# A change to a kernel

A Trainium2 kernel in raw Bass. Each change is traced through the code before it is run; then its result is given, and at the end why.

## The inputs

From the reference program:

~~~python
kernel_name = 'mk_conv_seq_d2_conv_nchw128_r4_f4dc82'
~~~

The reference program's inputs, by name, type and shape:

~~~text
x: float32 [32, 32, 16, 16]
L0_conv_ln1_w: float32 [32]
L0_conv_ln2_w: float32 [32]
L0_conv_dw_w: float32 [16, 1, 3, 3]
L0_conv_dw_b: float32 [16]
L0_conv_qkvl_w: float32 [32, 16, 1, 1]
L0_conv_qkvl_b: float32 [32]
L0_conv_fc1_w: float32 [128, 32, 1, 1]
L0_conv_fc1_b: float32 [128]
L0_conv_pos_w: float32 [128, 1, 3, 3]
L0_conv_pos_b: float32 [128]
L0_conv_fc2_w: float32 [32, 128, 1, 1]
L0_conv_fc2_b: float32 [32]
L1_conv_Wq: float32 [32, 32]
L1_conv_bq: float32 [32]
L1_conv_Wk: float32 [32, 32]
L1_conv_bk: float32 [32]
L1_conv_Wv: float32 [32, 32]
L1_conv_bv: float32 [32]
~~~

## The kernel

This version passes the check below.

~~~python
from contextlib import ExitStack
import concourse.bass as bass
from concourse import mybir
ALU = mybir.AluOpType
ACT = mybir.ActivationFunctionType
F32 = mybir.dt.float32
AX_X = mybir.AxisListType.X
P = 128
C = 32
G = P // C
B = 32
SIDE = 16
NPIX = SIDE * SIDE
HALVES = 2
BH = B // G // HALVES
COLS = BH * NPIX
BANK = 512
NB = COLS // BANK
C2, C4 = C // 2, C // 4
HID = 128
ROW = SIDE + 1
PROWS = (SIDE + 2) * BH + 1
PADDED = PROWS * ROW
INNER = BH * ROW + 1
ROWS = SIDE * BH
PAIRS = BH // 2
CLASSES = 4
POOLED = NPIX // 4
UNITS = BH * G
TILES = HALVES * G
BATCH_ORDER = [0, 2, 1, 3]
LN_EPS = 1e-5
TAPS = [(dy, dx) for dy in (-1, 0, 1) for dx in (-1, 0, 1)]
CENTRE = 4
ATTN_TAP_ORDER = [4, 0, 1, 2, 3, 5, 6, 7, 8]
ATTN_PE_TAPS = 4
ATTN_DVE_TAPS = len(ATTN_TAP_ORDER) - ATTN_PE_TAPS
ATTN_STEPS = NB * ATTN_PE_TAPS
MLP_PE_TAPS = [2, 2, 2, 2, 3, 3, 3, 4]
def mlp_tap_order():
    order, tail = [], []
    for i in range(TILES):
        own = [(i, tap) for tap in range(MLP_PE_TAPS[i], 9)]
        lead = own[:len(own) // 2]
        for j in range(max(len(tail), len(lead))):
            order += tail[j:j + 1] + lead[j:j + 1]
        tail = own[len(own) // 2:]
    return order + tail
TAP_ORDER = mlp_tap_order()
TAPS_DONE = {at: n + 1 for n, at in enumerate(TAP_ORDER)}
DVE_AT = {"m1": TAPS_DONE[0, 8], "X0": TAPS_DONE[3, 8] + 4, "keys0": TAPS_DONE[3, 8] + 6,
          "values0": TAPS_DONE[3, 8] + 8}
TAPS_AFTER_UNIT = [0, 0, 1, 1, 1, 1, 1, 1, 1, 1, 1, 1, 0, 0, 0, 0]
CONV7_AT = (3, 6)
EXP_PARTS = [range(0, 3), range(3, 9), range(9, UNITS)]
AV_LAG = 9
def columns(sizes):
    at, out = 0, {}
    for name, n in sizes:
        out[name] = (at, at + n)
        at += n
    return out, at
FIRST_COLS, FIRST_N = columns([("centre", P), ("ident", P), ("mean", P), ("ln1_w", 1), ("ln2_w", 1)])
SECOND_COLS, SECOND_N = columns([
    ("attn_w", 9), ("attn_b", 1), ("qk_w", 2 * G * C4),
    ("qk_brow", 2 * G * C4), ("ones", P), ("pool", CLASSES * P), ("keep", P), ("is_v", 1),
    ("attn_taps", ATTN_PE_TAPS * P),
])
THIRD_COLS, THIRD_N = columns([
    ("fc1_w", G * HID), ("fc1_b", 1), ("mlp_taps", P * 9), ("pos_w", 9), ("pos_b", 1),
    ("fc2_w", C), ("fc2_b", 1), ("wq", P), ("wk", P), ("wv", P), ("bq", 1), ("bk", 1), ("bv", P),
    ("minus_own", G),
])
def build(nc, x_in, first_in, second_in, third_in, out):
    with ExitStack() as ctx:
        def sb(name, shape):
            return ctx.enter_context(nc.sbuf_tensor(name, shape, F32))
        def sem(name):
            return ctx.enter_context(nc.semaphore(name))
        def half_sems(name):
            return [sem(f"{name}{H}") for H in range(HALVES)]
        ps = ctx.enter_context(nc.psum_tensor("ps", [P, 8, BANK], F32))
        x = sb("x", [P, HALVES, COLS])
        first = sb("first", [P, FIRST_N])
        second = sb("second", [P, SECOND_N])
        third = sb("third", [P, THIRD_N])
        padded = sb("padded", [P, HALVES * (1 + G), PADDED])
        acc = sb("acc", [P, TILES, COLS])
        eps_col = sb("eps_col", [P, 1])
        qk_tok = sb("qk_tok", [P, HALVES, PAIRS * CLASSES * 2 * G * C4])
        kf = sb("kf", [P, HALVES, PAIRS, P])
        qf = sb("qf", [P, HALVES, PAIRS, G * C4])
        att = sb("att", [P, HALVES, BH, C4])
        att_max = sb("att_max", [P, HALVES, BH])
        att_sum = sb("att_sum", [P, HALVES, BH])
        att_inv = sb("att_inv", [P, HALVES, BH])
        att_blocks = sb("att_blocks", [P, HALVES, BH, P])
        mix_w = sb("mix_w", [P, HALVES, BH, P])
        res1 = sb("res1", [P, HALVES, COLS])
        skip = sb("skip", [P, HALVES, COLS])
        m = sb("m", [P, HALVES, COLS])
        X = sb("X", [P, HALVES, COLS])
        v_tok = sb("v_tok", [P, HALVES * BH, 2, G, C])
        prob = sb("prob", [P, 2, G, 2, NPIX])
        k_bias = sb("k_bias", [P, G])
        smin = sb("smin", [P, HALVES * UNITS, 2])
        psum_row = sb("psum_row", [P, HALVES * BH, 2, G])
        inv_row = sb("inv_row", [P, HALVES * BH, 2, G])
        y_out = sb("y_out", [P, HALVES * BH, NPIX])
        def attn_acc(H):
            return acc[:, G * H, :]
        def squares(H):
            return acc[:, G * H + 1, :]
        def rstd(H):
            return acc[:, G * H + 2, :]
        def norm_parity(H):
            return acc[:, G * H + 3, :].rearrange("p (k n) -> p k n", k=CLASSES)
        def k_split(H):
            lo = HALVES + G * H
            return padded[:, lo:lo + G, :].rearrange("p n c -> p (n c)")[:, 0:G * COLS].rearrange(
                "p (g c) -> p g c", g=G)
        def c1(name):
            return first[:, FIRST_COLS[name][0]:FIRST_COLS[name][1]]
        def c2(name):
            return second[:, SECOND_COLS[name][0]:SECOND_COLS[name][1]]
        def c3(name):
            return third[:, THIRD_COLS[name][0]:THIRD_COLS[name][1]]
        def big(H):
            return ps[:, 4 * H:4 * H + NB, :]
        def conv_banks(H):
            return ps[:, 4 * H + NB:4 * H + 2 * NB, :]
        def small(H, which):
            return ps[:, 4 * H + NB + which, :]
        def flat(banks):
            return banks.rearrange("p n c -> p (n c)")
        def tap_view(buf, tap, bank=None):
            dy, dx = TAPS[tap]
            off = INNER + dy * BH * ROW + dx
            n = ROWS if bank is None else ROWS // NB
            off += 0 if bank is None else bank * n * ROW
            return padded[:, buf, off:off + n * ROW].rearrange("p (r s) -> p r s", s=ROW)[:, :, 0:SIDE]
        def rows(ap):
            return ap.rearrange("p (r s) -> p r s", s=SIDE)
        def by_batch(ap):
            return ap.rearrange("p (y b s) -> p b y s", b=BH, s=SIDE)
        def score_bank(H, u):
            return u % 3 if H == 0 else (4, 5, 6, 0, 1, 2)[u % 6]
        SCORES_AHEAD = (3, 6)
        def av_bank(H, b):
            return 3 if H == 0 else (7, 3)[b % 2]
        x_loaded = half_sems("x_loaded")
        first_loaded, second_loaded, third_loaded = sem("first_loaded"), sem("second_loaded"), sem("third_loaded")
        eps_set, attn_border_zeroed, kf_zeroed, blocks_zeroed, mlp_border_zeroed = (
            sem("eps_set"), sem("attn_border_zeroed"), sem("kf_zeroed"), sem("blocks_zeroed"),
            sem("mlp_border_zeroed"))
        centred, squared, var_ready, log_ready, rstd_ready, normed = (
            half_sems("centred"), half_sems("squared"), half_sems("var_ready"), half_sems("log_ready"),
            half_sems("rstd_ready"), half_sems("normed"))
        parity_split, qk_proj, qk_gelu, k_pooled, q_pooled, q_scaled = (
            half_sems("parity_split"), half_sems("qk_proj"), half_sems("qk_gelu"), half_sems("k_pooled"),
            half_sems("q_pooled"), half_sems("q_scaled"))
        att_scores, att_exp_in, att_exp, att_placed, att_turned, mix_ready = (
            half_sems("att_scores"), half_sems("att_exp_in"), half_sems("att_exp"), half_sems("att_placed"),
            half_sems("att_turned"), half_sems("mix_ready"))
        attn_conv_pe, attn_gelu, mixed, res1_ready = (
            half_sems("attn_conv_pe"), half_sems("attn_gelu"), half_sems("mixed"), half_sems("res1_ready"))
        attn_sum, skip_ready = half_sems("attn_sum"), half_sems("skip_ready")
        fc1_done, hid_gelu, conv_pe, conv_sum, conv_gelu = (
            sem("fc1_done"), sem("hid_gelu"), sem("conv_pe"), sem("conv_sum"), sem("conv_gelu"))
        fc2_done, X_ready = half_sems("fc2_done"), half_sems("X_ready")
        q_proj, q_ready, k_proj, k_low_ready, k_ready, v_proj, v_ready = (
            half_sems("q_proj"), half_sems("q_ready"), half_sems("k_proj"), half_sems("k_low_ready"),
            half_sems("k_ready"), half_sems("v_proj"), half_sems("v_ready"))
        k_bias_ready = sem("k_bias_ready")
        scores_done, min_ready, exp_done, v_scaled, av_done, y_ready, stored = (
            sem("scores_done"), sem("min_ready"), sem("exp_done"), sem("v_scaled"), sem("av_done"),
            sem("y_ready"), sem("stored"))
        dve_chain = sem("dve_chain")
        block = ctx.enter_context(nc.Block())
        @block.sync
        def _(sp):
            for H in range(HALVES):
                sp.dma_start(x[:, H, :], x_in[:, H * COLS:(H + 1) * COLS]).then_inc(x_loaded[H], 16)
            sp.dma_start(second[:, :], second_in).then_inc(second_loaded, 16)
            sp.dma_start(third[:, :], third_in).then_inc(third_loaded, 16)
            for beta in range(HALVES * BH):
                sp.wait_ge(y_ready, beta + 1)
                sp.dma_start(out[:, beta * NPIX:(beta + 1) * NPIX], y_out[:, beta, :]).then_inc(stored, 16)
            sp.wait_ge(stored, 16 * HALVES * BH)
        @block.gpsimd
        def _(pool):
            def zero_border(lo, hi, zeroed):
                tiles = padded[:, lo:hi, :]
                last_rows = (PROWS - 1 - BH) * ROW
                pool.memset(tiles[:, :, 0:BH * ROW], 0.0).then_inc(zeroed, 1)
                pool.memset(tiles[:, :, last_rows:PADDED], 0.0).then_inc(zeroed, 1)
                pool.memset(tiles[:, :, BH * ROW:last_rows].rearrange("p n (r s) -> p n r s", s=ROW)[:, :, :, 0:1],
                            0.0).then_inc(zeroed, 1)
            pool.memset(eps_col[:, :], LN_EPS).then_inc(eps_set, 1)
            zero_border(0, HALVES, attn_border_zeroed)
            pool.memset(kf[:, :, :, :], 0.0).then_inc(kf_zeroed, 1)
            pool.memset(att_blocks[:, :, :, :], 0.0).then_inc(blocks_zeroed, 1)
            zero_border(HALVES, HALVES + TILES, mlp_border_zeroed)
            pool.wait_ge(third_loaded, 16)
            for H in range(HALVES):
                pool.wait_ge(res1_ready[H], 1)
                pool.tensor_scalar(skip[:, H, :].rearrange("p (b y s) -> p b y s", b=BH, s=SIDE),
                                   by_batch(res1[:, H, :]), c3("fc2_b"), None, ALU.add).then_inc(skip_ready[H], 1)
        @block.tensor
        def _(pe):
            def centre(ln, H, src):
                for n in range(NB):
                    last = pe.matmul(big(H)[:, n, :], c1("centre"), src[:, H, n * BANK:(n + 1) * BANK],
                                     start=True, stop=True)
                last.then_inc(centred[H], 1)
            def variance(ln, H):
                pe.wait_ge(squared[H], ln + 1)
                for n in range(NB):
                    last = pe.matmul(big(H)[:, n, :], c1("mean"), squares(H)[:, n * BANK:(n + 1) * BANK],
                                     start=True, stop=True)
                last.then_inc(var_ready[H], 1)
            def qk(H):
                pe.wait_ge(parity_split[H], 1)
                pe.matmul(small(H, 0), c2("ones")[0:1, :],
                          c2("qk_brow")[0:1, :].unsqueeze(1).to_broadcast([1, PAIRS * CLASSES, 2 * G * C4]),
                          start=True, stop=False)
                for pair in range(PAIRS):
                    for cl in range(CLASSES):
                        at = (pair * CLASSES + cl) * 2 * G * C4
                        last = pe.matmul(small(H, 0)[:, at:at + 2 * G * C4],
                                         norm_parity(H)[:, cl, pair * P:(pair + 1) * P],
                                         c2("qk_w"), start=False, stop=(pair, cl) == (PAIRS - 1, CLASSES - 1))
                last.then_inc(qk_proj[H], 1)
            def attn_conv(H, first_step, last_step):
                pe.wait_ge(normed[H], 1)
                for step in range(first_step, last_step):
                    n, i = step // ATTN_PE_TAPS, step % ATTN_PE_TAPS
                    last = pe.matmul(big(H)[:, n, :], c2("attn_taps")[:, i * P:(i + 1) * P],
                                     tap_view(H, ATTN_TAP_ORDER[i], n), start=i == 0, stop=i == ATTN_PE_TAPS - 1)
                if last_step == ATTN_STEPS:
                    last.then_inc(attn_conv_pe[H], 1)
            def pool_queries(H):
                pe.wait_ge(qk_gelu[H], 1)
                q_cols = qk_tok[:, H, :].rearrange("p (a k w d) -> p a k w d", a=PAIRS, k=CLASSES, w=2)
                for cl in range(CLASSES):
                    last = pe.matmul(small(H, 1)[:, 64:64 + PAIRS * G * C4], c2("pool")[:, cl * P:(cl + 1) * P],
                                     q_cols[:, :, cl, 0, :], start=cl == 0, stop=cl == CLASSES - 1)
                last.then_inc(q_pooled[H], 1)
            def channel_scores(H):
                pe.wait_ge(k_pooled[H], 1)
                pe.wait_ge(q_scaled[H], 1)
                for b in BATCH_ORDER:
                    pair, half = b // 2, b % 2
                    lo = POOLED * half
                    last = pe.matmul(small(H, half)[:, 128 + pair * G * C4:128 + (pair + 1) * G * C4],
                                     kf[lo:lo + POOLED, H, pair, :], qf[lo:lo + POOLED, H, pair, :],
                                     start=True, stop=True)
                last.then_inc(att_scores[H], 1)
            def turn(H):
                pe.wait_ge(att_placed[H], 1)
                for b in range(BH):
                    last = pe.transpose(small(H, 0)[:, b * P:(b + 1) * P], att_blocks[:, H, b, :], c1("ident"))
                last.then_inc(att_turned[H], 1)
            def mix(H):
                pe.wait_ge(mix_ready[H], 1)
                pe.wait_ge(attn_gelu[H], 1)
                for s, b in enumerate(BATCH_ORDER):
                    at = b * NPIX
                    last = pe.matmul(big(H)[:, at // BANK, at % BANK:at % BANK + NPIX], mix_w[:, H, s, :],
                                     by_batch(attn_acc(H))[:, b, :, :], start=True, stop=True)
                last.then_inc(mixed[H], 1)
            def centre2(H):
                pe.wait_ge(res1_ready[H], 1)
                centre(1, H, res1)
            def fc1(i):
                H, g = i // G, i % G
                if g == 0:
                    pe.wait_ge(normed[H], 2)
                else:
                    pe.wait_ge(hid_gelu, i)
                w = c3("fc1_w")[:, g * HID:(g + 1) * HID]
                for n in range(NB):
                    last = pe.matmul(big(H)[:, n, :], w, m[:, H, n * BANK:(n + 1) * BANK], start=True, stop=True)
                last.then_inc(fc1_done, 1)
            def conv(i, banks=range(NB)):
                H, g = i // G, i % G
                pe.wait_ge(hid_gelu, i + 1)
                if g >= 1:
                    pe.wait_ge(conv_sum, TAPS_DONE[i - 1, MLP_PE_TAPS[i - 1]])
                for n in banks:
                    for tap in range(MLP_PE_TAPS[i]):
                        last = pe.matmul(conv_banks(H)[:, n, :], c3("mlp_taps")[:, tap * P:(tap + 1) * P],
                                         tap_view(HALVES + i, tap, n), start=tap == 0,
                                         stop=tap == MLP_PE_TAPS[i] - 1)
                if banks[-1] == NB - 1:
                    last.then_inc(conv_pe, 1)
            def fc2(H):
                pe.wait_ge(conv_gelu, G * (H + 1))
                for n in range(NB):
                    for part in range(2):
                        for g in range(G):
                            i = G * H + g
                            h = padded[:, HALVES + i, INNER:INNER + ROWS * ROW].rearrange(
                                "p (y b s) -> p b y s", b=BH, s=ROW)[:, :, :, 0:SIDE]
                            rhs = (h, by_batch(acc[:, i, :]))[part][:, 2 * n:2 * n + 2, :, :]
                            last = pe.matmul(big(H)[C * g:C * (g + 1), n, :], c3("fc2_w"), rhs,
                                             start=part == 0, stop=part == 1)
                last.then_inc(fc2_done[H], 1)
            def channel_proj(name, done, H, banks):
                for n in range(NB):
                    last = pe.matmul(banks[:, n, :], c3(name), X[:, H, n * BANK:(n + 1) * BANK],
                                     start=True, stop=True)
                last.then_inc(done[H], 1)
            def queries_and_keys(H):
                pe.wait_ge(X_ready[H], 1)
                channel_proj("wq", q_proj, H, big(H))
                channel_proj("wk", k_proj, H, conv_banks(H))
            def values(H):
                if H == 0:
                    pe.wait_ge(q_ready[0], 1)
                else:
                    pe.wait_ge(exp_done, UNITS)
                for b in range(BH):
                    for jt in range(2):
                        at = (2 * b + jt) * P
                        last = pe.matmul(ps[:, at // BANK, at % BANK:at % BANK + P],
                                         X[:, H, at:at + P], c3("wv"),
                                         start=True, stop=True)
                last.then_inc(v_proj[H], 1)
            def scores(H, u):
                b, g = u // G, u % G
                ahead = SCORES_AHEAD[H]
                if u == 0:
                    pe.wait_ge(q_ready[H], 1)
                    pe.wait_ge(k_ready[H], 1)
                    if H == 0:
                        pe.wait_ge(v_ready[0], 1)
                if H == 1 and u == 3:
                    pe.wait_ge(v_ready[1], 1)
                if u >= ahead:
                    pe.wait_ge(exp_done, UNITS * H + u - ahead + 1)
                for jt in range(2):
                    at = b * NPIX + jt * P
                    last = pe.matmul(ps[:, score_bank(H, u), jt * NPIX:(jt + 1) * NPIX],
                                     k_split(H)[:, g, at:at + P], m[:, H, b * NPIX:(b + 1) * NPIX],
                                     start=True, stop=True)
                last.then_inc(scores_done, 1)
            def weighted_values(H, b):
                beta = BH * H + b
                pe.wait_ge(v_scaled, beta + 1)
                if beta > 0 and (H, b) != (1, 0):
                    pe.wait_ge(y_ready, beta if H == 0 else max(BH, beta - 1))
                for jt in range(2):
                    for g in range(G):
                        last = pe.matmul(ps[C * g:C * (g + 1), av_bank(H, b), 0:NPIX], v_tok[:, beta, jt, g, :],
                                         prob[:, beta % 2, g, jt, :], start=jt == 0, stop=jt == 1)
                last.then_inc(av_done, 1)
            pe.wait_ge(first_loaded, 16)
            for H in range(HALVES):
                pe.wait_ge(x_loaded[H], 16)
                centre(0, H, x)
                variance(0, H)
            pe.wait_ge(second_loaded, 16)
            pe.wait_ge(attn_border_zeroed, 3)
            attn_conv(0, 0, 2)
            qk(0)
            attn_conv(0, 2, 4)
            pool_queries(0)
            attn_conv(0, 4, 5)
            pe.wait_ge(kf_zeroed, 1)
            channel_scores(0)
            attn_conv(0, 5, ATTN_STEPS)
            qk(1)
            pe.wait_ge(blocks_zeroed, 1)
            turn(0)
            attn_conv(1, 0, 2)
            pool_queries(1)
            attn_conv(1, 2, 3)
            mix(0)
            attn_conv(1, 3, 6)
            channel_scores(1)
            centre2(0)
            attn_conv(1, 6, ATTN_STEPS)
            variance(1, 0)
            turn(1)
            pe.wait_ge(third_loaded, 16)
            pe.wait_ge(mlp_border_zeroed, 3)
            mix(1)
            fc1(0)
            centre2(1)
            conv(0)
            variance(1, 1)
            fc1(1)
            fc1(2)
            conv(1)
            fc1(3)
            conv(2)
            fc1(4)
            conv(3)
            fc1(5)
            conv(4)
            fc1(6)
            conv(5)
            fc2(0)
            queries_and_keys(0)
            conv(6, range(0, 1))
            values(0)
            conv(6, range(1, NB))
            fc1(7)
            for u in range(UNITS):
                scores(0, u)
                if u == CONV7_AT[0]:
                    conv(7, range(0, 1))
                if u == CONV7_AT[1]:
                    conv(7, range(1, NB))
                if u >= 6 and u % G == 2:
                    weighted_values(0, (u - 6) // G)
            weighted_values(0, BH - 1)
            fc2(1)
            queries_and_keys(1)
            values(1)
            for u in range(UNITS):
                scores(1, u)
                if u >= AV_LAG and (u - AV_LAG) % G == 0:
                    weighted_values(1, (u - AV_LAG) // G)
            for b in range((UNITS - 1 - AV_LAG) // G + 1, BH):
                weighted_values(1, b)
        @block.scalar
        def _(act):
            def square(ln, H):
                act.wait_ge(centred[H], ln + 1)
                act.activation(squares(H), flat(big(H)), ACT.Square).then_inc(squared[H], 1)
            def inverse_root(ln, H):
                act.wait_ge(var_ready[H], ln + 1)
                act.activation(rstd(H), flat(big(H)), ACT.Ln, bias=eps_col[:, :]).then_inc(log_ready[H], 1)
                act.wait_ge(log_ready[H], ln + 1)
                act.activation(rstd(H), rstd(H), ACT.Exp, scale=-0.5).then_inc(rstd_ready[H], 1)
            def split_parities(H):
                act.wait_ge(normed[H], 1)
                whole = padded[:, H, INNER:INNER + ROWS * ROW].rearrange("p (y b s) -> p b y s", b=BH, s=ROW)
                for cl in range(CLASSES):
                    last = act.activation(
                        norm_parity(H)[:, cl, :].rearrange("p (b i j) -> p b i j", b=BH, j=SIDE // 2),
                        whole[:, :, cl // 2::2, cl % 2:SIDE:2], ACT.Copy)
                last.then_inc(parity_split[H], 1)
            def qk_act(H):
                act.wait_ge(qk_proj[H], 1)
                act.activation(qk_tok[:, H, :], small(H, 0), ACT.Gelu).then_inc(qk_gelu[H], 1)
            def scale_queries(H):
                act.wait_ge(q_pooled[H], 1)
                act.activation(qf[:, H, :, :].rearrange("p a d -> p (a d)"),
                               small(H, 1)[:, 64:64 + PAIRS * G * C4], ACT.Copy, scale=1.0 / 9.0
                               ).then_inc(q_scaled[H], 1)
            def channel_exp(H):
                act.wait_ge(att_exp_in[H], 1)
                act.activation(att[:, H, :, :], att[:, H, :, :], ACT.Exp).then_inc(att_exp[H], 1)
            def attn_act(H):
                act.wait_ge(second_loaded, 16)
                act.wait_ge(attn_sum[H], ATTN_DVE_TAPS + 1)
                act.activation(attn_acc(H), attn_acc(H), ACT.Gelu, bias=c2("attn_b")).then_inc(attn_gelu[H], 1)
            def hidden(i):
                act.wait_ge(fc1_done, i + 1)
                act.activation(tap_view(HALVES + i, CENTRE), rows(flat(big(i // G))),
                               ACT.Gelu, bias=c3("fc1_b")).then_inc(hid_gelu, 1)
            def conv_act(i):
                act.wait_ge(conv_sum, TAPS_DONE[i, 8])
                act.activation(acc[:, i, :], acc[:, i, :], ACT.Gelu, bias=c3("pos_b")).then_inc(conv_gelu, 1)
            def queries(H):
                act.wait_ge(q_proj[H], 1)
                act.activation(m[:, H, :], flat(big(H)), ACT.Identity, bias=c3("bq")).then_inc(q_ready[H], 1)
            def high_keys(H):
                act.wait_ge(k_bias_ready, 1)
                act.wait_ge(k_low_ready[H], 1)
                for g in range(2, G):
                    last = act.activation(k_split(H)[:, g, :], flat(conv_banks(H)),
                                          ACT.Identity, scale=c3("minus_own")[:, g:g + 1], bias=k_bias[:, g:g + 1])
                last.then_inc(k_ready[H], 1)
            def pixel_exp(H, units):
                for u in units:
                    b, g = u // G, u % G
                    beta, unit = BH * H + b, UNITS * H + u
                    act.wait_ge(min_ready, unit + 1)
                    if g == 0 and beta >= 2:
                        act.wait_ge(av_done, beta - 1)
                    for jt in range(2):
                        last = act.activation(prob[:, beta % 2, g, jt, :],
                                              ps[:, score_bank(H, u), jt * NPIX:(jt + 1) * NPIX],
                                              ACT.Exp, scale=-1.0, bias=smin[:, unit, jt:jt + 1],
                                              accum_out=psum_row[:, beta, jt, g:g + 1])
                    last.then_inc(exp_done, 1)
            act.dma_start(first[:, :], first_in).then_inc(first_loaded, 16)
            act.preload_act_table_set("natural_log_exp_and_others")
            act.wait_ge(eps_set, 1)
            square(0, 0)
            inverse_root(0, 0)
            square(0, 1)
            split_parities(0)
            inverse_root(0, 1)
            split_parities(1)
            act.preload_act_table_set("gelu_and_others")
            qk_act(0)
            scale_queries(0)
            act.preload_act_table_set("natural_log_exp_and_others")
            channel_exp(0)
            act.preload_act_table_set("gelu_and_others")
            qk_act(1)
            attn_act(0)
            scale_queries(1)
            act.preload_act_table_set("natural_log_exp_and_others")
            channel_exp(1)
            square(1, 0)
            inverse_root(1, 0)
            act.preload_act_table_set("gelu_and_others")
            attn_act(1)
            act.wait_ge(third_loaded, 16)
            hidden(0)
            square(1, 1)
            act.preload_act_table_set("natural_log_exp_and_others")
            inverse_root(1, 1)
            act.preload_act_table_set("gelu_and_others")
            hidden(1)
            hidden(2)
            conv_act(0)
            hidden(3)
            hidden(4)
            conv_act(1)
            hidden(5)
            conv_act(2)
            hidden(6)
            conv_act(3)
            queries(0)
            high_keys(0)
            hidden(7)
            for i, units in enumerate(EXP_PARTS):
                conv_act(G + i)
                act.preload_act_table_set("natural_log_exp_and_others")
                pixel_exp(0, units)
                act.preload_act_table_set("gelu_and_others")
            conv_act(TILES - 1)
            act.preload_act_table_set("natural_log_exp_and_others")
            queries(1)
            high_keys(1)
            pixel_exp(1, range(UNITS))
        @block.vector
        def _(dve):
            count = [0]
            def link(ins):
                count[0] += 1
                ins.then_inc(dve_chain, 1)
                dve.wait_ge(dve_chain, count[0])
            def attn_taps(H, js):
                for j in js:
                    tap = ATTN_TAP_ORDER[ATTN_PE_TAPS + j]
                    w = c2("attn_w")[:, tap:tap + 1]
                    if j == 0:
                        dve.wait_ge(normed[H], 1)
                        dve.tensor_scalar(rows(attn_acc(H)), tap_view(H, tap), w, None, ALU.mult
                                          ).then_inc(attn_sum[H], 1)
                    else:
                        dve.wait_ge(attn_sum[H], j)
                        dve.scalar_tensor_tensor(out=rows(attn_acc(H)), in0=tap_view(H, tap), scalar=w,
                                                 in1=rows(attn_acc(H)), op0=ALU.mult, op1=ALU.add
                                                 ).then_inc(attn_sum[H], 1)
            def add_pe_taps(H):
                dve.wait_ge(attn_conv_pe[H], 1)
                dve.wait_ge(attn_sum[H], ATTN_DVE_TAPS)
                dve.tensor_tensor(attn_acc(H), attn_acc(H), flat(big(H)), ALU.add).then_inc(attn_sum[H], 1)
            def pool_keys(H):
                dve.wait_ge(qk_gelu[H], 1)
                k_cols = qk_tok[:, H, :].rearrange("p (a k w g d) -> p a w g d k", a=PAIRS, k=CLASSES, w=2, g=G)
                for pair in range(PAIRS):
                    ins = dve.tensor_reduce(
                        kf[:, H, pair, :].rearrange("p (g s) -> p g s", g=G)[:, :, C - C4:C],
                        k_cols[:, pair, 1, :, :, :], AX_X, ALU.max)
                ins.then_inc(k_pooled[H], 1)
            def softmax_in(H):
                dve.wait_ge(att_scores[H], 1)
                blocks = conv_banks(H)[:, :, 128:128 + PAIRS * G * C4].rearrange(
                    "p h (a g d) -> p h a g d", a=PAIRS, g=G)
                for g in range(G):
                    ins = dve.tensor_copy(
                        att[C * g:C * (g + 1), H, :, :].rearrange("p (h a) d -> p h a d", h=2),
                        blocks[C * g:C * (g + 1), :, :, g, :])
                link(ins)
                link(dve.tensor_reduce(att_max[:, H, :], att[:, H, :, :], AX_X, ALU.max))
                dve.tensor_tensor(att[:, H, :, :], att[:, H, :, :],
                                  att_max[:, H, :].unsqueeze(2).to_broadcast([P, BH, C4]), ALU.subtract
                                  ).then_inc(att_exp_in[H], 1)
            def softmax_out(H):
                dve.wait_ge(att_exp[H], 1)
                link(dve.tensor_reduce(att_sum[:, H, :], att[:, H, :, :], AX_X, ALU.add))
                link(dve.reciprocal(att_inv[:, H, :], att_sum[:, H, :]))
                link(dve.tensor_scalar(att_inv[:, H, :], att_inv[:, H, :], c2("is_v"), None, ALU.mult))
                for g in range(G):
                    sl = slice(C * g, C * (g + 1))
                    ins = dve.tensor_tensor(att_blocks[sl, H, :, C * (g + 1) - C4:C * (g + 1)], att[sl, H, :, :],
                                            att_inv[sl, H, :].unsqueeze(2).to_broadcast([C, BH, C4]), ALU.mult)
                ins.then_inc(att_placed[H], 1)
            def mix_weights(H):
                dve.wait_ge(att_turned[H], 1)
                dve.tensor_tensor(mix_w[:, H, :, :], small(H, 0).rearrange("p (b c) -> p b c", b=BH),
                                  c2("keep").unsqueeze(1).to_broadcast([P, BH, P]), ALU.add
                                  ).then_inc(mix_ready[H], 1)
            def residual(H):
                dve.wait_ge(mixed[H], 1)
                dve.tensor_tensor(by_batch(res1[:, H, :]),
                                  big(H).rearrange("p n (b y s) -> p (n b) y s", y=SIDE, s=SIDE),
                                  by_batch(x[:, H, :]), ALU.add).then_inc(res1_ready[H], 1)
            def normalise(H):
                dve.wait_ge(rstd_ready[H], 2)
                dve.wait_ge(res1_ready[H], 1)
                dve.scalar_tensor_tensor(out=m[:, H, :], in0=res1[:, H, :], scalar=c1("ln2_w"),
                                         in1=rstd(H), op0=ALU.mult, op1=ALU.mult).then_inc(normed[H], 1)
            def conv_taps(first_step, last_step):
                for i, tap in TAP_ORDER[first_step:last_step]:
                    if tap == MLP_PE_TAPS[i]:
                        dve.wait_ge(conv_pe, i + 1)
                        so_far = flat(conv_banks(i // G))
                    else:
                        dve.wait_ge(conv_sum, TAPS_DONE[i, tap - 1])
                        so_far = acc[:, i, :]
                    dve.scalar_tensor_tensor(out=rows(acc[:, i, :]), in0=tap_view(HALVES + i, tap),
                                             scalar=c3("pos_w")[:, tap:tap + 1], in1=rows(so_far),
                                             op0=ALU.mult, op1=ALU.add).then_inc(conv_sum, 1)
            def finish_block(H):
                dve.wait_ge(fc2_done[H], 1)
                dve.wait_ge(skip_ready[H], 1)
                dve.tensor_tensor(X[:, H, :], flat(big(H)), skip[:, H, :], ALU.add).then_inc(X_ready[H], 1)
            def keys(H):
                dve.wait_ge(k_proj[H], 1)
                for g in range(2):
                    ins = dve.tensor_scalar(k_split(H)[:, g, :], flat(conv_banks(H)),
                                            c3("bk"), c3("minus_own")[:, g:g + 1], ALU.add, ALU.mult)
                ins.then_inc(k_low_ready[H], 1)
            def values(H):
                dve.wait_ge(v_proj[H], 1)
                dve.tensor_tensor(v_tok[:, H * BH:(H + 1) * BH, :, :, :].rearrange("p b j g c -> p (b j) (g c)"),
                                  ps[:, 0:NB, :].rearrange("p n (t c) -> p (n t) c", c=P),
                                  c3("bv").unsqueeze(1).to_broadcast([P, 2 * BH, P]), ALU.add
                                  ).then_inc(v_ready[H], 1)
            def minima(H, u):
                unit = UNITS * H + u
                dve.wait_ge(scores_done, unit + 1)
                dve.tensor_reduce(smin[:, unit, :],
                                  ps[:, score_bank(H, u), :].rearrange("p (t i) -> p t i", t=2),
                                  AX_X, ALU.min).then_inc(min_ready, 1)
            def scale_values(H, b):
                beta = BH * H + b
                dve.wait_ge(exp_done, G * (beta + 1))
                dve.wait_ge(v_ready[H], 1)
                link(dve.reciprocal(inv_row[:, beta, :, :], psum_row[:, beta, :, :]))
                v = v_tok[:, beta, :, :, :].rearrange("p j g c -> p (j g) c")
                dve.tensor_tensor(v, v, inv_row[:, beta, :, :].rearrange("p j g -> p (j g)").unsqueeze(2)
                                  .to_broadcast([P, 2 * G, C]), ALU.mult).then_inc(v_scaled, 1)
            def finish(H, b):
                beta = BH * H + b
                dve.wait_ge(av_done, beta + 1)
                dve.tensor_tensor(y_out[:, beta, :], ps[:, av_bank(H, b), 0:NPIX],
                                  X[:, H, b * NPIX:(b + 1) * NPIX], ALU.add).then_inc(y_ready, 1)
            def normalise_input(H):
                dve.wait_ge(x_loaded[H], 16)
                dve.wait_ge(first_loaded, 16)
                dve.wait_ge(rstd_ready[H], 1)
                dve.scalar_tensor_tensor(out=tap_view(H, CENTRE), in0=rows(x[:, H, :]), scalar=c1("ln1_w"),
                                         in1=rows(rstd(H)), op0=ALU.mult, op1=ALU.mult
                                         ).then_inc(normed[H], 1)
            normalise_input(0)
            dve.wait_ge(second_loaded, 16)
            dve.wait_ge(attn_border_zeroed, 3)
            attn_taps(0, range(0, 2))
            normalise_input(1)
            attn_taps(0, range(2, ATTN_DVE_TAPS))
            dve.wait_ge(kf_zeroed, 1)
            pool_keys(0)
            attn_taps(1, range(0, 1))
            softmax_in(0)
            attn_taps(1, range(1, 2))
            dve.wait_ge(blocks_zeroed, 1)
            softmax_out(0)
            attn_taps(1, range(2, 3))
            mix_weights(0)
            add_pe_taps(0)
            pool_keys(1)
            attn_taps(1, range(3, ATTN_DVE_TAPS))
            residual(0)
            softmax_in(1)
            softmax_out(1)
            add_pe_taps(1)
            mix_weights(1)
            normalise(0)
            residual(1)
            dve.wait_ge(third_loaded, 16)
            dve.wait_ge(mlp_border_zeroed, 3)
            dve.tensor_scalar(k_bias[:, :], c3("minus_own"), c3("bk"), None, ALU.mult).then_inc(k_bias_ready, 1)
            conv_taps(0, DVE_AT["m1"])
            normalise(1)
            conv_taps(DVE_AT["m1"], DVE_AT["X0"])
            finish_block(0)
            conv_taps(DVE_AT["X0"], DVE_AT["keys0"])
            keys(0)
            conv_taps(DVE_AT["keys0"], DVE_AT["values0"])
            values(0)
            at = DVE_AT["values0"]
            for u in range(UNITS):
                minima(0, u)
                if u >= 5 and u % G == 1:
                    scale_values(0, u // G - 1)
                if u >= 8 and u % G == 0:
                    finish(0, u // G - 2)
                conv_taps(at, at + TAPS_AFTER_UNIT[u])
                at += TAPS_AFTER_UNIT[u]
            conv_taps(at, at + 2)
            at += 2
            scale_values(0, BH - 1)
            finish(0, BH - 2)
            conv_taps(at, len(TAP_ORDER))
            finish(0, BH - 1)
            finish_block(1)
            keys(1)
            values(1)
            for u in range(UNITS):
                minima(1, u)
                if u >= 6 and u % G == 2:
                    scale_values(1, (u - 6) // G)
                if u >= 11 and u % G == 3:
                    finish(1, (u - 11) // G)
            scale_values(1, BH - 1)
            finish(1, BH - 2)
            finish(1, BH - 1)
def kernel(x, L0_conv_ln1_w, L0_conv_ln2_w, L0_conv_dw_w, L0_conv_dw_b, L0_conv_qkvl_w, L0_conv_qkvl_b,
           L0_conv_fc1_w, L0_conv_fc1_b, L0_conv_pos_w, L0_conv_pos_b, L0_conv_fc2_w, L0_conv_fc2_b,
           L1_conv_Wq, L1_conv_bq, L1_conv_Wk, L1_conv_bk, L1_conv_Wv, L1_conv_bv):
    import numpy as np
    import concourse.bacc as bacc
    from concourse.bass_utils import run_bass_kernel_spmd
    f = np.float32
    def arr(a):
        return np.asarray(a)
    def tiled(a):
        return np.tile(arr(a).reshape(-1, 1), (G, 1))
    def blocks(w):
        w = arr(w)
        out = np.zeros((P, P), f)
        for g in range(G):
            out[C * g:C * (g + 1), C * g:C * (g + 1)] = w
        return out
    def diagonal(v):
        out = np.zeros((len(v), len(v)), f)
        out[np.arange(len(v)), np.arange(len(v))] = v
        return out
    slot = np.arange(P) % C
    centre = blocks(np.eye(C, dtype=f) - f(1) / f(C))
    ident = np.eye(P, dtype=f)
    mean = blocks(np.full((C, C), f(1) / f(C)))
    side2 = SIDE // 2
    pool = np.zeros((P, CLASSES, P), f)
    for cl in range(CLASSES):
        for half in range(2):
            for i in range(side2):
                for j in range(side2):
                    for a in ((i,) if cl // 2 == 0 else (i - 1, i)):
                        for b in ((j,) if cl % 2 == 0 else (j - 1, j)):
                            if a >= 0 and b >= 0:
                                pool[half * POOLED + a * side2 + b, cl, half * POOLED + i * side2 + j] = 1
    keep = diagonal((slot < C - C4).astype(f))
    is_v = (slot >= C - C4).astype(f).reshape(P, 1)
    minus_own = np.where(np.arange(P)[:, None] // C == np.arange(G)[None, :], f(-1), f(0)).astype(f)
    ones = np.zeros((P, P), f)
    ones[0] = 1
    dw = arr(L0_conv_dw_w).reshape(C2, 9)
    wall = arr(L0_conv_qkvl_w).reshape(4, C4, C2)
    ball = arr(L0_conv_qkvl_b).reshape(4, C4)
    taps = []
    for tap in ATTN_TAP_ORDER[:ATTN_PE_TAPS]:
        w = np.zeros((C, C), f)
        w[:C2, :C2] = diagonal(dw[:, tap])
        if tap == CENTRE:
            w[C2:, C2:C2 + C4] = wall[3].T
            w[C2:, C2 + C4:] = wall[2].T
        taps.append(blocks(w))
    attn_w = np.zeros((C, 9), f)
    attn_w[:C2] = dw
    attn_b = np.concatenate([arr(L0_conv_dw_b), ball[3], ball[2]])
    qk_w = np.zeros((P, 2, G, C4), f)
    qk_brow = np.zeros((P, 2, G, C4), f)
    for g in range(G):
        for which in range(2):
            qk_w[C * g + C2:C * (g + 1), which, g] = wall[which].T
            qk_brow[0, which, g] = ball[which]
    fc1 = arr(L0_conv_fc1_w).reshape(HID, C).T
    fc1_w = np.zeros((P, G, HID), f)
    for g in range(G):
        fc1_w[C * g:C * (g + 1), g] = fc1
    pos = arr(L0_conv_pos_w).reshape(HID, 9)
    def side_by_side(cols, n, **parts):
        out = np.zeros((P, n), f)
        for name, (a, b) in cols.items():
            out[:, a:b] = parts[name].reshape(P, b - a)
        return out
    first = side_by_side(FIRST_COLS, FIRST_N, centre=centre, ident=ident, mean=mean,
                         ln1_w=tiled(L0_conv_ln1_w), ln2_w=tiled(L0_conv_ln2_w))
    second = side_by_side(SECOND_COLS, SECOND_N, attn_taps=np.concatenate(taps, 1), attn_w=np.tile(attn_w, (G, 1)),
                          attn_b=tiled(attn_b), qk_w=qk_w, qk_brow=qk_brow, ones=ones, pool=pool, keep=keep,
                          is_v=is_v)
    third = side_by_side(THIRD_COLS, THIRD_N, fc1_w=fc1_w, fc1_b=arr(L0_conv_fc1_b),
                         mlp_taps=np.concatenate([diagonal(pos[:, t]) for t in range(9)], 1), pos_w=pos,
                         pos_b=arr(L0_conv_pos_b), fc2_w=arr(L0_conv_fc2_w).reshape(C, HID).T,
                         fc2_b=tiled(L0_conv_fc2_b), wq=blocks(arr(L1_conv_Wq).T), wk=blocks(arr(L1_conv_Wk).T),
                         wv=blocks(arr(L1_conv_Wv).T), bq=tiled(L1_conv_bq), bk=tiled(L1_conv_bk),
                         bv=np.broadcast_to(np.tile(arr(L1_conv_bv), G), (P, P)),
                         minus_own=minus_own)
    xs = arr(x).reshape(G, HALVES, BH, C, SIDE, SIDE).transpose(0, 3, 1, 4, 2, 5).reshape(P, HALVES * COLS)
    nc = bacc.Bacc("TRN2", target_bir_lowering=False, num_devices=1)
    arrays = {"x_in": np.ascontiguousarray(xs), "first_in": first, "second_in": second, "third_in": third}
    args = [nc.dram_tensor(n, a.shape, F32, kind="ExternalInput").ap() for n, a in arrays.items()]
    args.append(nc.dram_tensor("y", (P, HALVES * COLS), F32, kind="ExternalOutput").ap())
    build(nc, *args)
    r = run_bass_kernel_spmd(nc, [arrays], core_ids=[0])
    y = np.asarray(r.results[0]["y"]).reshape(G, C, HALVES, BH, SIDE, SIDE)
    return y.transpose(0, 2, 3, 1, 4, 5).reshape(B, C, SIDE, SIDE)
~~~

## The check

Each version is built for the chip and then run in the instruction-level simulator with its race detector on. The run must end, and the outputs must be finite and agree with the reference within bounds. A version can fail by a data race, a semaphore race, a deadlock, NaN or inf, wrong values, a read of memory that it has not written, or a refusal by the build. The simulator fills memory that was never written with NaN and refuses most reads of bytes that still belong to an earlier tile. The race detector takes semaphore waits and drains, with what follows from them, as order. Queue order serves between TensorE's matmuls and transposes, except in the row-tile case below; on another engine it does not order a compute instruction's write after an earlier compute instruction's read, whatever the distance. It also counts as data races, when nothing orders them, two engines on one PSUM bank and 32-partition quadrant, reads included; two matmuls from different row tiles of one tiling mode into one bank and quadrant; and two Pool instructions in which different Q7 cores both read or both write the same 16 partitions, the cores being counted from each operand's start partition. A wait on an engine's compute instruction covers its earlier compute instructions. Most reads of SBUF or PSUM bytes last written under another tensor's name are refused, padding included.

## Change 1, to the kernel above

~~~diff
--- before.py
+++ after.py
@@ -36,7 +36,7 @@
 ATTN_PE_TAPS = 4
 ATTN_DVE_TAPS = len(ATTN_TAP_ORDER) - ATTN_PE_TAPS
 ATTN_STEPS = NB * ATTN_PE_TAPS
-MLP_PE_TAPS = [2, 2, 2, 2, 3, 3, 3, 4]
+MLP_PE_TAPS = [1, 1, 2, 2, 3, 3, 3, 5]
 def mlp_tap_order():
     order, tail = [], []
     for i in range(TILES):
~~~

### Trace

1. There is one hunk. `MLP_PE_TAPS` goes from [2,2,2,2,3,3,3,4] to [1,1,2,2,3,3,3,5]. It feeds `TAP_ORDER`, `TAPS_DONE`, `DVE_AT`, the loops and waits of `conv(i)`, the PSUM-reading tap in `conv_taps`, and `conv_act` thresholds. It touches conv banks 2,3 and 6,7, `acc`, `conv_sum` and `conv_pe`. No shape changes.

2. The order is rebuilt by hand, written tile:tap. Own counts are 8,8,7,7,6,6,6,4, total 52 (formerly 51).
Steps 1-4: 0:1..0:4.
Steps 5-12: 0:5,1:1,0:6,1:2,0:7,1:3,0:8,1:4.
Steps 13-19: 1:5,2:2,1:6,2:3,1:7,2:4,1:8.
Steps 20-26: 2:5,3:2,...,2:8.
Steps 27-33: 3:5,4:3,...,3:8.
Steps 34-39: 4:6,5:3,4:7,5:4,4:8,5:5.
Steps 40-45: 5:6,6:3,5:7,6:4,5:8,6:5.
Steps 46-50: 6:6,7:5,6:7,7:6,6:8.
Steps 51-52: 7:7,7:8.
Last taps by tile fall at 11,19,26,33,38,44,50,52.

3. Is every tap added exactly once? `for tap in range(MLP_PE_TAPS[i])` covers 0..n-1 on TensorE, and `range(MLP_PE_TAPS[i], 9)` covers the rest on VectorE. Tile 0 has one matmul per bank with start and stop both true, which overwrites. Tile 7 has five, with start at tap 0 and stop at tap 4. `mlp_taps` holds `P * 9` columns, so tap 4 is in range. The sum is complete.

4. Does each accumulating VectorE step order its read of `acc`? Tile 0 tap 1 takes `tap == MLP_PE_TAPS[i]`, waits `conv_pe` 1 and reads banks 2,3. Tap 2 waits `conv_sum` 1. 1:2 at step 8 waits 6. 7:5 waits `conv_pe` 8 and 7:6 waits 47. Each wait names an earlier step, so the read-after-write hazard is closed by semaphore rather than by queue order.

5. Can TensorE overwrite conv banks still being read? `conv(i)` waits `TAPS_DONE[i - 1, MLP_PE_TAPS[i - 1]]`: conv(1) waits 1, conv(2) waits 6, conv(3) waits 14, conv(5) waits 28, conv(6) waits 35, conv(7) waits 41. Each is the previous tile's only PSUM-reading tap. Bank conflicts are ruled out there.

6. Early deadlock question: `m1` = 11, so `normalise(1)` follows 1:3, which needs `conv_pe` 2. conv(1) comes after fc1(2), which waits `hid_gelu` 2. hidden(1) follows `inverse_root(1, 1)`, fed by variance(1,1), and none of these needs `normed[1]` 2. The first user of that is fc1(4), later in TensorE order. No cycle arises.

7. Middle: hidden(3) follows conv_act(0), threshold 11. Step 14 needs conv(2), which needs hid_gelu 3 and step 6, with fc1(3) ahead of it needing hid_gelu 3. Step 21 needs conv(3), hence hidden(3). Step 28 needs conv(4), after fc1(5), which waits hid_gelu 5; hidden(4) precedes conv_act(1). Step 35 needs conv(5) and hid_gelu 6, where hidden(5) waits 19. All advance.

8. `X0` = 37, `keys0` = 39, `values0` = 41. finish_block(0) needs fc2(0), whose conv_gelu 4 needs step 33. Step 41 (6:3) needs all of conv(6), whose waits are step 35 and hid_gelu 7; the interposed TensorE values(0) waits only q_ready. VectorE `values(0)` comes after, and conv(7)'s threshold 41 is met.

9. Does `keys(0)` overwrite padded tiles still read? It waits `k_proj[0]`, behind fc2(0) and conv_gelu 4, behind step 33. The chain covers all tile 0-3 tap reads. keys(1) is likewise behind conv_gelu 8 and step 52.

10. Unit loop: `at` starts at 41, and after unit u in 2..11 it is 40+u. Exp unit 3 sits behind conv_act(5), threshold 44, met after u=4. `scale_values(0, 0)` at u=5 needs exp_done 4, so it is satisfied. Step 47 (7:5) runs after u=7 and needs conv(7), finished after scores(0,6), which needs exp_done 4. Exp unit 9 is behind threshold 50, met after u=10. scores(0,12) first needs exp_done 10, while minima(11) needs only exp_done 9. The loop drains.

11. Tail: `at` = 51 and `conv_taps(at, at + 2)` slices 51:53, giving only step 52. Then `at` = 53 and the final slice is empty. Could a tap be skipped or repeated? The slices 0:11, 11:37, 37:39, 39:41, 41:51, 51:53 and 53:52 cover 52 entries once. conv_act(7) at 52 is released before scale_values(0,3).

12. Are `acc` tiles reused too early? 1:1 at step 6 overwrites `squares(0)`, read by variance(1,0), which is behind rstd_ready. 2:2 at step 14 overwrites `rstd(0)`, whose reader normalise(0) is covered by normed, fc1 and `conv_pe`. `rstd(1)` is overwritten at step 41, behind fc1(4)'s normed wait and conv_pe 7.

13. Every derived threshold moves with the list, and the literal schedules still meet it. The riskiest access is conv(7) overwriting banks 6,7 after 6:3, closed by its `conv_sum` wait at 41. The forecast is a pass.

Verdict before the run: it passes the check (chance of passing: 96 in 100).

### Result

The version passed the check.

## Why change 1 passed

A near version deadlocked:

~~~text
DeadlockException: Deadlock detected!
simulate(): machine quiescent with 26 timeline(s) still parked — deadlock:
  Core 0: ACT waits for DVE, DVE waits for ACT.
  Core 0: ACT is stuck at I-638 (Activation, ker
~~~

From that version to this one:

~~~diff
--- before.py
+++ after.py
@@ -37,5 +37,5 @@
 ATTN_DVE_TAPS = len(ATTN_TAP_ORDER) - ATTN_PE_TAPS
 ATTN_STEPS = NB * ATTN_PE_TAPS
-MLP_PE_TAPS = [2, 2, 2, 3, 2, 3, 3, 5]
+MLP_PE_TAPS = [1, 1, 2, 2, 3, 3, 3, 5]
 def mlp_tap_order():
     order, tail = [], []
~~~

The tightest place is the hand-over between ScalarE and VectorE in the first unit loop. `scale_values(0, 0)` runs at u=5, before that unit's tap, and waits `exp_done` 4. The fourth increment comes from exp unit 3, which `EXP_PARTS` places behind `conv_act(5)` and its wait on `TAPS_DONE[5, 8]`. The literals allow `DVE_AT["values0"]`, which is `TAPS_DONE[3, 8] + 8`, plus the three taps after u=2, 3 and 4. So `TAPS_DONE[5, 8]` must be at most `TAPS_DONE[3, 8] + 11`.

With [1, 1, 2, 2, 3, 3, 3, 5], 3:8 is tap 33 and 5:8 is tap 44. Exactly 44 taps are issued by then, with none to spare.

In the near version, [2, 2, 2, 3, 2, 3, 3, 5], 3:8 is tap 29 and 5:8 is tap 42, but only 40 taps are issued. ScalarE waits for `conv_sum` 42 while VectorE waits for `exp_done` 4. That matches "ACT waits for DVE, DVE waits for ACT"; I-638, an Activation, is likely `conv_act(5)`'s.

The rule comes from the code's own waits and program order. The next threshold, 6:8 at tap 50, is issued after u=10, before `minima(0, 12)` needs `exp_done` 10 through TensorE.

On a chip. No chip run of this version is shown, and a pass in the simulator leaves that open.

The trace in hindsight. The forecast was right. Step 10 decided it: 40+u gives 44 after u=4, equal to the threshold in front of exp unit 3, before `scale_values(0, 0)` needs `exp_done` 4. It found the inequality that the near version breaks, though it did not remark that the margin is zero. Recounted: 52 taps, last taps at 11, 19, 26, 33, 38, 44, 50 and 52, and the slices in step 11 all agree. The pass confirms in the simulator that the middle chain in steps 7 and 8, and the reuse of banks and `acc` tiles in steps 5 and 12, are ordered. No step rested on unseen lines.

To carry over. When a table change reshuffles a generated order while other placements stay literal, recompute every threshold against the work issued before each opposing wait. Here, compare `TAPS_DONE[5, 8]` with the taps VectorE has issued before `scale_values(0, 0)`, because the margin can be zero.
